# A change to a kernel

A Trainium2 kernel in Tile. Each change is traced through the code before it is run; then its result is given, and at the end why.

## The inputs

From the reference program:

~~~python
kernel_name = 'mk_cond_resid_d2_seqx_r8_4ef627'
~~~

The reference program's inputs, by name, type and shape:

~~~text
x: float32 [64, 32, 512]
itok_B_0_15: int32 [64]
itok_Bx16_0_63: int32 [64, 16]
itok_B_207_1644: int32 [64]
L0_cond_weights: float32 [16, 32, 32]
L1_cond_Wq: float32 [4096, 512]
L1_cond_Wk: float32 [1024, 512]
L1_cond_Wv: float32 [1024, 512]
L1_cond_Wo: float32 [512, 4096]
L1_cond_q_norm_w: float32 [128]
L1_cond_k_norm_w: float32 [128]
L1_cond_k_cache: float32 [64, 32, 8, 128]
L1_cond_v_cache: float32 [64, 32, 8, 128]
~~~

## The kernel

This version passes the check below. Parts that the changes do not touch are left out, as marked.

~~~python
import math
from contextlib import ExitStack
import numpy as np
import concourse.bass as bass
import concourse.tile as tile
from concourse import mybir
from concourse.masks import make_identity
from concourse._compat import with_exitstack
F32 = mybir.dt.float32
I32 = mybir.dt.int32
AF = mybir.ActivationFunctionType
ALU = mybir.AluOpType
AX = mybir.AxisListType
PSUM = bass.MemoryType.PSUM
DRAM = bass.MemoryType.DRAM
P = 128
B, S, HID = 64, 32, 512
D, HQ, HK = 128, 32, 8
REP = HQ // HK
PAGES, PSIZE, NPP = 64, 32, 16
L = NPP * PSIZE
LK = L + S
NCOND = 16
BT = P // S
NT = B // BT
NHH = 2
GH = HK // NHH
QH = GH * REP
KC = HID // P
VC = L // P
THETA = 10000.0
EPS = 1e-6
SCALE = 1.0 / math.sqrt(D)
NEG = -1e30
PSLOT = P // PSIZE
TWO_PI = 2.0 * math.pi
C1 = 6.28125
C2 = float((np.float32(TWO_PI - C1).view(np.uint32) & np.uint32(0xFFFFF000)).view(np.float32))
# ... lines 39 to 47 stand in the diff
    ctx: ExitStack,
    tc: tile.TileContext,
    x: bass.AP,
    cond: bass.AP,
    lens: bass.AP,
    lens_row: bass.AP,
    pages: bass.AP,
    pages_v: bass.AP,
    w_cond: bass.AP,
    wq: bass.AP,
    wk: bass.AP,
    wv: bass.AP,
    wo: bass.AP,
    qn_w: bass.AP,
    kn_w: bass.AP,
    kt: bass.AP,
    vc: bass.AP,
    inv_freq: bass.AP,
    out: bass.AP,
):
    nc = tc.nc
# ... lines 69 to 104 stand in the diff
    sin = const.tile([P, NT, HD], F32, tag="sin", name="sin")
# ... lines 106 to 122 stand in the diff
        nc.vector.scalar_tensor_tensor(red, turns, -C2, red, ALU.mult, ALU.add)
        nc.vector.scalar_tensor_tensor(red, turns, -C3, red, ALU.mult, ALU.add)
        nc.vector.tensor_scalar(red, red, PI_IN, -PI_IN, ALU.min, ALU.max)
        nc.scalar.activation(sin[:, t0:t1, :].rearrange("p t f -> p (t f)"), red, AF.Sin)
        nc.scalar.activation(turns, red, AF.Abs)
        nc.scalar.activation(
            cos[:, t0:t1, :].rearrange("p t f -> p (t f)"),
            turns,
            AF.Sin,
# ... lines 132 to 169 stand in the diff
    v_tab = [
        dram.tile([ZROW + 1, GH * (D + 1)], F32, tag=f"v_tab{hh}", name=f"v_tab{hh}")
        for hh in range(NHH)
    ]
    acc_d = [dram.tile([P, HID], F32, tag=f"acc_d{t}", name=f"acc_d{t}") for t in range(NT)]
    def run(exact):
        with ExitStack() as pools:
            steps_of(exact, pools)
    def steps_of(exact, pools):
        def pool(name, bufs, **kw):
            return pools.enter_context(
                tc.tile_pool(name=f"{name}_{int(exact)}", bufs=bufs, **kw)
            )
        wpool = pool("weights", 1)
        kv = pool("kv", 1 if exact else 2)
        act = pool("act", 2)
        work = pool("work", 2)
        small = pool("small", 4)
        if exact:
# ... lines 189 to 192 left out
        else:
            ps_s = pool("ps_s", 2, space=PSUM)
            ps_o = pool("ps_o", 2, space=PSUM)
            ps_p = pool("ps_p", BT, space=PSUM)
        uid = f"x{int(exact)}"
        v_bufs = [
            wpool.tile([P, VC, GH, D + 1], F32, tag=f"v{i}", name=f"v{i}_{uid}")
            for i in range(2)
        ]
        vn_bufs = [
            wpool.tile([P, GH, D + 1], F32, tag=f"vn{i}", name=f"vn{i}_{uid}")
# ... lines 204 to 210 stand in the diff
                src = wo[(hh * QH + g * REP) * D : (hh * QH + (g + 1) * REP) * D, :]
            else:
                src = (wk if kind == "k" else wv)[:, hh * GH * D : (hh + 1) * GH * D]
            t = wpool.tile(
                [P, 4, 512], F32, tag=f"w{kind}{g}", name=f"w{kind}{g}_{hh}_{uid}"
            )
            wt[kind, hh, g] = t
# ... lines 218 to 226 stand in the diff
                out=w_sel,
                out_offset=None,
                in_=w_cond,
                in_offset=bass.IndirectOffsetOnAxis(ap=cond_idx[:, t : t + 1], axis=0),
            )
            return w_sel
        def load_x(t):
            xt = work.tile([P, HID], F32, tag="acc", name=f"xt_{t}_{uid}", bufs=3)
            nc.sync.dma_start(xt, x[t * P : (t + 1) * P, :])
            return xt, load_cond_weights(t)
        last_k = []
# ... lines 238 to 244 stand in the diff
                    engines=[mybir.EngineType.SP],
                    min_val=0,
                    max_val=PAGES - 1,
                    skip_runtime_bounds_check_because="a block table names pages of the cache",
                )
            for j in range(NPP):
                ins = nc.sync.dma_start(
                    k_raw[:, j, :, :].rearrange("p g r -> p (g r)"),
                    kt[hh, bass.ds(page[j], 1)].rearrange("o d e -> (o d) e"),
                )
            last_k[:] = [ins.ins]
# ... lines 256 to 313 stand in the diff
                st.acc = work.tile([P, HID], F32, tag="acc", name=f"acc_{st.name}", bufs=3)
                nc.sync.dma_start(st.acc, acc_d[t])
                st.x1t = work.tile([P, KC, P], F32, tag="x1t", name=f"x1t_{st.name}", bufs=1)
# ... lines 317 to 332 stand in the diff
            pm = ps_p.tile([P, KC, P], F32, tag="pp", name=f"px1t_{st.name}")
            for c in range(KC):
                nc.tensor.transpose(pm[:, c, :], st.acc[:, c * P : (c + 1) * P], ident)
            st.x1t = work.tile([P, KC, P], F32, tag="x1t", name=f"x1t_{st.name}", bufs=1)
            nc.scalar.copy(st.x1t, pm)
            nc.sync.dma_start(x1t_d[st.t], st.x1t.rearrange("p c q -> p (c q)"))
        def rot_tables(st):
            st.rot = {}
            c, s = cos[:, st.t, :], sin[:, st.t, :]
            for name, w in norm_w.items():
                cw = work.tile(
                    [P, 2, HD],
                    F32,
                    tag=f"cw_{name}",
                    name=f"cw_{name}_{st.name}",
                    bufs=1,
                )
                sw = work.tile(
                    [P, 2, HD],
                    F32,
                    tag=f"sw_{name}",
                    name=f"sw_{name}_{st.name}",
                    bufs=1,
                )
                w1, w2 = w[:, 0:HD], w[:, HD:D]
                nc.gpsimd.tensor_tensor(cw[:, 0, :], w1, c, ALU.mult)
                nc.gpsimd.tensor_tensor(cw[:, 1, :], w2, c, ALU.mult)
                nc.vector.scalar_tensor_tensor(
                    sw[:, 0, :], w2, -1.0, s, ALU.mult, ALU.mult
                )
                nc.gpsimd.tensor_tensor(sw[:, 1, :], w1, s, ALU.mult)
                st.rot[name] = cw, sw
# ... lines 365 to 371 left out
        def norm_rope(st, pp, name, kind):
            cw, sw = st.rot[kind]
            p4 = pp.rearrange("p (h e f) -> p h e f", h=4, e=2)
            sq = work.tile([P, 4, D], F32, tag="w2", name=f"sq_{name}", bufs=1)
            nc.scalar.activation(
                sq.rearrange("p h d -> p (h d)"), pp, AF.Square, scale=1.0 / math.sqrt(D)
            )
            ms = small.tile([P, 4], F32, tag="ms", name=f"ms_{name}")
            nc.vector.tensor_reduce(ms, sq, AX.X, ALU.add)
            nc.vector.tensor_scalar_add(ms, ms, EPS)
            rs = small.tile([P, 4], F32, tag="rs", name=f"rs_{name}")
            nc.gpsimd.tensor_tensor(rs, ms, minus_half, ALU.pow)
            r = work.tile([P, 4, 2, HD], F32, tag="w1", name=f"rope_{name}")
            u = work.tile([P, 4, 2, HD], F32, tag="w2", name=f"ropeu_{name}", bufs=1)
            nc.vector.tensor_tensor(
                r.rearrange("p h e f -> p h (e f)"),
                pp.rearrange("p (h d) -> p h d", h=4),
                cw.rearrange("p e f -> p (e f)").unsqueeze(1).to_broadcast([P, 4, D]),
                ALU.mult,
            )
            for e in range(2):
                nc.vector.tensor_tensor(
                    u[:, :, e, :],
                    p4[:, :, 1 - e, :],
                    sw[:, e, :].unsqueeze(1).to_broadcast([P, 4, HD]),
                    ALU.mult,
                )
            nc.vector.tensor_tensor(r, r, u, ALU.add)
            rd = r.rearrange("p h e f -> p h (e f)")
            nc.vector.tensor_tensor(
                rd, rd, rs.unsqueeze(2).to_broadcast([P, 4, D]), ALU.mult
            )
            return rd
        def transposed(rd, name):
            pt = ps_p.tile([P, 4, P], F32, tag="pp", name=f"pt_{name}")
            for h in range(4):
# ... lines 408 to 414 stand in the diff
        def k_b(st):
            pt = transposed(st.k_rope, f"k_{st.name}")
            st.kn = act.tile([P, GH, P], F32, tag="kn", name=f"kn_{st.name}")
            nc.scalar.copy(st.kn, pt)
        def v_a(st):
            pp = project(st, wt["v", st.hh, 0], f"pp_v_{st.name}")
            st.vn = vn_bufs[st.n % 2]
            nc.scalar.copy(st.vn[:, :, 0:D], pp.rearrange("p (g d) -> p g d", g=GH))
        def q_a(st, g):
            name = f"q_{st.name}_{g}"
            pp = project(st, wt["q", st.hh, g], f"pp_{name}")
            st.qt[g] = norm_rope(st, pp, name, "q")
        def q_b(st, g):
            pt = transposed(st.qt[g], f"q_{st.name}_{g}")
            qt = act.tile([P, BT, REP, S], F32, tag=f"qt{g}", name=f"qt_{st.name}_{g}")
            nc.scalar.copy(
                qt.rearrange("p b h s -> p h b s"),
                pt.rearrange("p h (b s) -> p h b s", b=BT),
            )
            st.qt[g] = qt
        def out_proj(st):
            po = ps_p.tile([P, HID], F32, tag="pp", name=f"pout_{st.name}")
            for i in range(QH):
                nc.tensor.matmul(
                    po,
                    st.ot[:, i, :],
                    wt["o", st.hh, i // 4][:, i % 4, :],
                    start=(i == 0),
                    stop=(i == QH - 1),
                )
            nc.vector.tensor_tensor(st.acc, po, st.acc, ALU.add)
            if st.hh == 0:
# ... lines 447 to 461 stand in the diff
            def __init__(self, st, bt):
                self.st, self.bt = st, bt
                self.n = st.n * BT + bt
                self.name = f"{st.name}_{bt}"
                self.b = st.t * BT + bt
                self.k_raw = load_k(st.hh, self.b)
                self.k, self.pr = {}, {}
            def load_values(self):
                self.v_t = load_v(self.st.hh, self.b)
        def queries(ba, g):
            return ba.st.qt[g][:, ba.bt].rearrange("p h s -> p (h s)")
        def head_keys(ba, g):
            k = work.tile([P, NPP, PSIZE], F32, tag="kh", name=f"kh_{ba.name}_{g}", bufs=4)
            nc.vector.tensor_copy(k, ba.k_raw[:, :, g, :])
            ba.k[g] = k.rearrange("p j r -> p (j r)")
        def scores(ba, g):
            ps = ps_s.tile([P, VC, P], F32, tag="ps", name=f"ps_{ba.name}_{g}")
            for c in range(VC):
                nc.tensor.matmul(
                    ps[:, c, :],
                    ba.k[g][:, c * P : (c + 1) * P],
                    queries(ba, g),
                    start=True,
                    stop=True,
                )
            pr = work.tile([P, VC, P], F32, tag="pr", name=f"pr_{ba.name}_{g}", bufs=3)
            nc.scalar.activation(pr, ps, AF.Exp, scale=SCALE)
            ba.pr[g] = pr
        def new_scores(st):
            ps = ps_p.tile([P, GH, P], F32, tag="pp", name=f"psn_{st.name}")
            for g in range(GH):
                for bt in range(BT):
                    own = slice(bt * S, (bt + 1) * S)
                    nc.tensor.matmul(
                        ps[own, g, :],
                        st.kn[:, g, own],
                        st.qt[g][:, bt].rearrange("p h s -> p (h s)"),
                        start=True,
                        stop=True,
                    )
            st.pn = work.tile([P, GH, P], F32, tag="pn", name=f"pn_{st.name}", bufs=1)
            nc.scalar.activation(st.pn, ps, AF.Exp, scale=SCALE)
        def new_values(st, g0):
            if g0 == 0:
                st.nv = work.tile(
                    [P, BT, GH, D + 1], F32, tag="nv", name=f"nv_{st.name}", bufs=1
                )
            pv = [
                ps_p.tile([P, 2, D + 1], F32, tag="pp", name=f"pnv_{st.name}_{g0}_{bt}")
                for bt in range(BT)
            ]
            for i in range(2):
                for bt in range(BT):
                    own = slice(bt * S, (bt + 1) * S)
                    nc.tensor.matmul(
                        pv[bt][:, i, :],
                        st.pn[own, g0 + i, :],
                        st.vn[own, g0 + i, :],
                        start=True,
                        stop=True,
                    )
            for bt in range(BT):
                nc.scalar.copy(st.nv[:, bt, g0 : g0 + 2, :], pv[bt])
        def values(ba, g):
            if g % 2 == 0:
                ba.po = ps_o.tile([P, 2, D + 1], F32, tag="po", name=f"po_{ba.name}_{g}")
            for c in range(VC):
                nc.tensor.matmul(
                    ba.po[:, g % 2, :],
                    ba.pr[g][:, c, :],
                    ba.v_t[:, c, g, :],
                    start=(c == 0),
                    stop=(c == VC - 1),
                )
            if g == 0:
                ba.o = work.tile([P, GH, D], F32, tag="o", name=f"o_{ba.name}", bufs=1)
            if g % 2:
                both = slice(g - 1, g + 1)
                t = ba.st.nv[:, ba.bt, both, :]
                nc.vector.tensor_tensor(t, ba.po, t, ALU.add)
                rd = rden[:, ba.n, both]
                nc.vector.reciprocal(rd, t[:, :, D])
                nc.vector.tensor_tensor(
                    ba.o[:, both, :],
                    t[:, :, 0:D],
                    rd.unsqueeze(2).to_broadcast([P, 2, D]),
                    ALU.mult,
                )
        def turn(ba):
            nc.vector.transpose(
                ba.st.ot[:, :, ba.bt * S : (ba.bt + 1) * S],
                ba.o.rearrange("p g (j d) -> p (g j) d", d=S),
            )
        def exact_batch(ba, key_no):
            st, bt = ba.st, ba.bt
            ba.load_values()
            vn_b = kv.tile([S, GH, D + 1], F32, tag="vn_b", name=f"vn_b_{ba.name}")
            nc.gpsimd.dma_start(vn_b, st.vn[bt * S : (bt + 1) * S, :, :])
            mask = kv.tile([P, LK], F32, tag="mask", name=f"mask_{ba.name}")
            nc.vector.tensor_scalar(
                mask, key_no, lens_all[:, ba.b : ba.b + 1], NEG, ALU.is_ge, ALU.mult
            )
            for g in range(GH):
                name = f"{ba.name}_{g}"
# ... lines 566 to 570 left out
                nc.tensor.matmul(
                    ps[:, L:LK],
                    q,
                    st.kn[:, g, bt * S : (bt + 1) * S],
# ... lines 575 to 577 left out
                p = work.tile([P, LK], F32, tag="sm", name=f"sm_{name}")
                nm = small.tile([P, 1], F32, tag="nm", name=f"nm_{name}")
                nc.vector.tensor_tensor_reduce(
                    p, ps, mask, -SCALE, 3.0e38, ALU.add, ALU.min, nm
# ... lines 582 to 586 left out
                nc.vector.tensor_scalar(p, p, rd, None, ALU.mult)
                pt = ps_t.tile([P, VC, P], F32, tag="pt", name=f"ppt_{name}")
                for c in range(VC):
                    nc.tensor.transpose(pt[:, c, :], p[:, c * P : (c + 1) * P], ident)
                po = ps_o.tile([P, 2, P], F32, tag="po", name=f"po_{name}")
                nc.tensor.transpose(po[0:S, 1, :], p[:, L:LK], ident)
                pts = work.tile([P, VC + 1, P], F32, tag="pts", name=f"pts_{name}")
                nc.scalar.copy(pts[:, 0:VC, :], pt)
                nc.scalar.copy(pts[0:S, VC, :], po[0:S, 1, :])
                o = po[:, 0, :]
                for c in range(VC):
                    nc.tensor.matmul(
                        o, ba.v_t[:, c, g, 0:D], pts[:, c, :], start=(c == 0), stop=False
                    )
                nc.tensor.matmul(
                    o, vn_b[:, g, 0:D], pts[0:S, VC, :], start=False, stop=True
                )
                nc.vector.tensor_copy(
                    st.ot[:, g * REP : (g + 1) * REP, bt * S : (bt + 1) * S],
                    o.rearrange("p (h s) -> p h s", h=REP),
                )
        steps = [Step(n) for n in range(NHH * NT)]
        x_next = load_x(0)
        if exact:
            nc.gpsimd.memset(vn_bufs[0], 0.0)
            nc.gpsimd.memset(vn_bufs[1], 0.0)
            key_no = wpool.tile([P, LK], F32, tag="key_no", name="key_no")
            key_no_i = work.tile([P, LK], I32, tag="sm", name="key_no_i")
            nc.gpsimd.iota(key_no_i, pattern=[[1, LK]], base=0, channel_multiplier=0)
            nc.vector.tensor_copy(key_no, key_no_i)
            nc.vector.memset(key_no[:, L:LK], -1e9)
            for st in steps:
                if st.t == 0:
                    load_w("k", st.hh)
# ... lines 621 to 628 stand in the diff
                k_b(st)
                v_a(st)
                for g in range(GH):
                    q_a(st, g)
                    q_b(st, g)
                new_ot(st)
                for bt in range(BT):
# ... lines 636 to 695 stand in the diff
                    scores(this, g)
                    if slot == 0:
# ... lines 698 to 709 stand in the diff
                    if g == 1 and turned is not None:
                        turn(turned)
                    if later is not None:
# ... lines 713 to 720 stand in the diff
                if n < NHH * NT * BT:
                    later = Batch(steps[n // BT], n % BT)
        values(*valued)
        turn(turned)
        out_proj(steps[-1])
        rd = rden.rearrange("p n g -> p (n g)")
        good = work.tile([P, NHH * NT * BT * GH], F32, tag="w1", name="good")
        nc.vector.tensor_scalar(good, rd, DEN_LOW, None, ALU.is_ge)
        nc.vector.scalar_tensor_tensor(good, rd, DEN_HIGH, good, ALU.is_le, ALU.mult)
        count = small.tile([P, 1], F32, tag="ms", name="count")
        nc.vector.tensor_reduce(count, good, AX.X, ALU.add)
        ones = small.tile([P, 1], F32, tag="rs", name="ones")
        nc.vector.memset(ones, 1.0)
        pc = ps_p.tile([1, 1], F32, tag="pp", name="pcount")
        nc.tensor.matmul(pc, count, ones, start=True, stop=True)
        nc.vector.tensor_scalar(
            redo, pc, float(P * NHH * NT * BT * GH), None, ALU.not_equal
# ... lines 738 to 743 stand in the diff
def _laid_out(i):
    c = np.ascontiguousarray
    by_token = lambda a: c(np.repeat(a, S).reshape(NT, P).T)
    bt = i["itok_Bx16_0_63"]
    return {
        "x": c(i["x"]).reshape(B * S, HID),
        "cond": by_token(i["itok_B_0_15"]),
        "lens": by_token(i["itok_B_207_1644"]),
        "lens_row": c(i["itok_B_207_1644"]).reshape(1, B),
        "pages": c(bt),
        "pages_v": c(np.repeat(bt.reshape(B * VC, PSLOT), PSIZE, axis=1).T),
        "w_cond": c(i["L0_cond_weights"]).reshape(NCOND * S, S),
# ... lines 756 to 759 left out
        "qn_w": c(i["L1_cond_q_norm_w"]).reshape(1, D),
        "kn_w": c(i["L1_cond_k_norm_w"]).reshape(1, D),
        "kt": c(
            i["L1_cond_k_cache"]
            .reshape(PAGES, PSIZE, NHH, GH, D)
            .transpose(2, 0, 4, 3, 1)
        ).reshape(NHH, PAGES, D, GH * PSIZE),
        "vc": c(i["L1_cond_v_cache"]).reshape(PAGES * PSIZE * NHH, GH * D),
        "inv_freq": (THETA ** (-np.arange(0, D, 2) / D)).astype(np.float32).reshape(1, D // 2),
    }
def kernel(**inputs):
# ... lines 771 to 774 left out
    for name, a in _laid_out({k: np.asarray(v) for k, v in inputs.items()}).items():
        arrays[f"in_{name}_dram"] = a
        args.append(
            nc.dram_tensor(
                f"in_{name}_dram", a.shape, mybir.dt.from_np(a.dtype), kind="ExternalInput"
            ).ap()
        )
    args.append(nc.dram_tensor("out_0_dram", (B * S, HID), F32, kind="ExternalOutput").ap())
# ... lines 783 to 785 left out
    return r.results[0]["out_0_dram"].reshape(B, S, HID)
~~~

## The check

Each version is built for the chip and then run in the instruction-level simulator with its race detector on. The run must end, and the outputs must be finite and agree with the reference within bounds. A version can fail by a data race, a semaphore race, a deadlock, NaN or inf, wrong values, a read of memory that it has not written, or a refusal by the build. The simulator fills memory that was never written with NaN and refuses most reads of bytes that still belong to an earlier tile. Tile gives a tile its slot at its first write; tiles of one tag take their slots in the order in which the code first writes them, while other ready work may be reordered; a deadlock over slots is found when the kernel is built.

## Change 1, to the kernel above

~~~diff
--- before.py
+++ after.py
@@ -39,9 +39,10 @@
 C3 = TWO_PI - C1 - C2
 ROUND = 12582912.0
 PI_IN = 3.1415925
+ZROW = PAGES * PSIZE
+DIRECT = 2 * BT
 PIECES = PAGES * PSIZE // P
-ZROW = PAGES * PSIZE
-DIRECT = BT
+TRIG = 2
 DEN_LOW, DEN_HIGH = 1e-15, 1e15
 @with_exitstack
 def cond_resid_paged_attention_kernel(
@@ -69,36 +70,41 @@
     HD = D // 2
     const = ctx.enter_context(tc.tile_pool(name="const", bufs=1))
     dram = ctx.enter_context(tc.tile_pool(name="dram", bufs=1, space=DRAM))
+    whole = ExitStack()
+    whole.enter_context(
+        tc.manual_schedule(engines={mybir.EngineType.SP, mybir.EngineType.Pool})
+    )
+    opening = ExitStack()
+    opening.enter_context(tc.manual_schedule())
     cond_sb = const.tile([P, NT], I32, tag="cond", name="cond_sb")
     nc.sync.dma_start(cond_sb, cond)
+    lens_sb = const.tile([P, NT], I32, tag="lens", name="lens_sb")
+    nc.scalar.dma_start(lens_sb, lens)
+    freq = const.tile([P, HD], F32, tag="freq", name="freq")
+    nc.scalar.dma_start(freq, inv_freq.partition_broadcast(P))
+    norm_w = {}
+    for name, src in (("q", qn_w), ("k", kn_w)):
+        norm_w[name] = const.tile([P, D], F32, tag=f"norm_{name}", name=f"norm_{name}")
+        nc.scalar.dma_start(norm_w[name], src.partition_broadcast(P))
     pages_sb = const.tile([B, NPP], I32, tag="pages", name="pages_sb")
-    nc.sync.dma_start(pages_sb, pages)
-    pages_v_sb = const.tile([P, B * VC], I32, tag="pages_v", name="pages_v_sb")
-    nc.sync.dma_start(pages_v_sb, pages_v)
-    lens_sb = const.tile([P, NT], I32, tag="lens", name="lens_sb")
-    nc.sync.dma_start(lens_sb, lens)
+    nc.scalar.dma_start(pages_sb, pages)
     lens_all_i = const.tile([P, B], I32, tag="lens_all_i", name="lens_all_i")
-    nc.sync.dma_start(lens_all_i, lens_row.partition_broadcast(P))
+    nc.scalar.dma_start(lens_all_i, lens_row.partition_broadcast(P))
     part_i = const.tile([P, 1], I32, tag="part_i", name="part_i")
     nc.gpsimd.iota(part_i, pattern=[[0, 1]], base=0, channel_multiplier=1)
+    ident = const.tile([P, P], F32, tag="ident", name="ident")
+    make_identity(nc, ident)
     row_i = const.tile([P, 1], I32, tag="row_i", name="row_i")
     nc.vector.tensor_scalar(row_i, part_i, S - 1, None, ALU.bitwise_and)
     row = const.tile([P, 1], F32, tag="row", name="row")
     nc.vector.tensor_copy(row, row_i)
+    cond_idx = const.tile([P, NT], I32, tag="cond_idx", name="cond_idx")
+    nc.vector.tensor_scalar(cond_idx, cond_sb, float(S), row, ALU.mult, ALU.add)
     part = const.tile([P, 1], F32, tag="part", name="part")
     nc.vector.tensor_copy(part, part_i)
-    cond_idx = const.tile([P, NT], I32, tag="cond_idx", name="cond_idx")
-    nc.vector.tensor_scalar(cond_idx, cond_sb, float(S), row, ALU.mult, ALU.add)
-    ident = const.tile([P, P], F32, tag="ident", name="ident")
-    make_identity(nc, ident)
     v_idx = const.tile([P, B, VC], I32, tag="v_idx", name="v_idx")
-    valid = const.tile([P, B, VC], F32, tag="valid", name="valid")
-    v_row = const.tile([P, B * VC], I32, tag="v_row", name="v_row")
-    norm_w = {}
-    for name, src in (("q", qn_w), ("k", kn_w)):
-        w = const.tile([P, D], F32, tag=f"norm_{name}", name=f"norm_{name}")
-        norm_w[name] = w, src
-    freq = const.tile([P, HD], F32, tag="freq", name="freq")
+    valid = const.tile([P, DIRECT, VC], F32, tag="valid", name="valid")
+    v_row = const.tile([P, DIRECT * VC], I32, tag="v_row", name="v_row")
     pos = const.tile([P, NT], F32, tag="pos", name="pos")
     lens_all = const.tile([P, B], F32, tag="lens_all", name="lens_all")
     cos = const.tile([P, NT, HD], F32, tag="cos", name="cos")
@@ -106,17 +112,22 @@
     half_pi = const.tile([P, 1], F32, tag="half_pi", name="half_pi")
     minus_half = const.tile([P, GH], F32, tag="minus_half", name="minus_half")
     rden = const.tile([P, NHH * NT * BT, GH], F32, tag="rden", name="rden")
-    def angles(t0, t1, tmp):
-        n = (t1 - t0) * HD
-        ang, turns, red = (tmp[:, i, 0:n] for i in range(3))
-        for t in range(t0, t1):
-            nc.vector.tensor_scalar(
-                ang[:, (t - t0) * HD : (t - t0 + 1) * HD],
-                freq,
-                pos[:, t : t + 1],
-                None,
-                ALU.mult,
-            )
+    key_no = {}
+    def positions():
+        nc.vector.memset(half_pi, math.pi / 2)
+        nc.vector.memset(minus_half, -0.5)
+        nc.vector.tensor_copy(pos, lens_sb)
+        nc.vector.tensor_scalar(pos, pos, row, None, ALU.add)
+    def angles(t0, tmp):
+        t1 = t0 + TRIG
+        n = TRIG * HD
+        ang, turns, red = (tmp[:, i, :] for i in range(3))
+        nc.vector.tensor_tensor(
+            ang.rearrange("p (t f) -> p t f", f=HD),
+            freq.unsqueeze(1).to_broadcast([P, TRIG, HD]),
+            pos[:, t0:t1].unsqueeze(2).to_broadcast([P, TRIG, HD]),
+            ALU.mult,
+        )
         nc.vector.tensor_scalar(turns, ang, 1.0 / TWO_PI, ROUND, ALU.mult, ALU.add)
         nc.vector.tensor_scalar(turns, turns, ROUND, None, ALU.subtract)
         nc.vector.scalar_tensor_tensor(red, turns, -C1, ang, ALU.mult, ALU.add)
@@ -132,38 +143,34 @@
             bias=half_pi,
             scale=-1.0,
         )
-    def tables_a(tmp):
-        for name in norm_w:
-            w, src = norm_w[name]
-            nc.sync.dma_start(w, src.partition_broadcast(P))
-            norm_w[name] = w
-        nc.sync.dma_start(freq, inv_freq.partition_broadcast(P))
-        nc.vector.memset(half_pi, math.pi / 2)
-        nc.vector.memset(minus_half, -0.5)
-        nc.vector.tensor_copy(pos, lens_sb)
-        nc.vector.tensor_scalar(pos, pos, row, None, ALU.add)
-        angles(0, 1, tmp)
-    def gather_rows(at):
-        nc.vector.tensor_copy(lens_all, lens_all_i)
+    def keys_there(to, n):
         for c in range(VC):
-            key = const.tile([P, 1], F32, tag=f"key{c}", name=f"key{c}")
-            nc.vector.tensor_scalar_add(key, part, float(c * P))
-            nc.vector.tensor_scalar(valid[:, :, c], lens_all, key, None, ALU.is_gt)
+            nc.vector.tensor_scalar(to[:, :, c], lens_all[:, 0:n], key_no[c], None, ALU.is_gt)
+    def cached_rows(pages_at):
         row2 = const.tile([P, 1], F32, tag="row2", name="row2")
         nc.vector.tensor_scalar(row2, row, float(NHH), None, ALU.mult)
         nc.vector.tensor_scalar(
-            v_row, pages_v_sb, float(PSIZE * NHH), row2, ALU.mult, ALU.add
+            v_row,
+            pages_at[:, 0 : DIRECT * VC],
+            float(PSIZE * NHH),
+            row2,
+            ALU.mult,
+            ALU.add,
         )
+        nc.vector.tensor_copy(lens_all, lens_all_i)
+        for c in range(VC):
+            key_no[c] = const.tile([P, 1], F32, tag=f"key{c}", name=f"key{c}")
+            nc.vector.tensor_scalar_add(key_no[c], part, float(c * P))
+        keys_there(valid, DIRECT)
+    def table_rows(pages_at, there, at):
+        keys_there(there.rearrange("p (b c) -> p b c", c=VC), B)
         past = const.tile([P, 1], F32, tag="past", name="past")
         nc.vector.tensor_scalar_add(past, row, -float(ZROW))
-        nc.vector.tensor_scalar(at, pages_v_sb, float(PSIZE), past, ALU.mult, ALU.add)
-        nc.vector.tensor_tensor(at, at, valid.rearrange("p b c -> p (b c)"), ALU.mult)
+        nc.vector.tensor_scalar(at, pages_at, float(PSIZE), past, ALU.mult, ALU.add)
+        nc.vector.tensor_tensor(at, at, there, ALU.mult)
         nc.vector.tensor_scalar_add(
             v_idx.rearrange("p b c -> p (b c)"), at, float(ZROW)
         )
-    def tables_b(kv):
-        for t0, t1 in ((1, NT // 2), (NT // 2, NT)):
-            angles(t0, t1, kv.tile([P, 3, 8 * HD], F32, tag="k_t", name=f"trig{t0}"))
     x1t_d = [
         dram.tile([P, KC * P], F32, tag=f"x1t_d{t}", name=f"x1t_d{t}") for t in range(NT)
     ]
@@ -204,7 +211,7 @@
             for i in range(2)
         ]
         wt = {}
-        def load_w(kind, hh, g=0, eng=None):
+        def load_w(kind, hh, g=0):
             if kind == "q":
                 src = wq[:, (hh * QH + g * REP) * D : (hh * QH + (g + 1) * REP) * D]
             elif kind == "o":
@@ -218,9 +225,9 @@
             if kind == "o" and not exact:
                 src = src.rearrange("(h j p) e -> h p j e", h=REP, p=S)
                 for h in range(REP):
-                    (eng or nc.gpsimd).dma_start(t[h * S : (h + 1) * S, :, :], src[h])
+                    nc.sync.dma_start(t[h * S : (h + 1) * S, :, :], src[h])
                 return
-            (eng or nc.gpsimd).dma_start(t, src.rearrange("(c p) e -> p c e", p=P))
+            nc.sync.dma_start(t, src.rearrange("(c p) e -> p c e", p=P))
         def load_cond_weights(t):
             w_sel = work.tile([P, S], F32, tag="w_sel", name=f"w_sel_{t}_{uid}")
             nc.gpsimd.indirect_dma_start(
@@ -238,7 +245,7 @@
         def load_k(hh, b):
             k_raw = kv.tile([P, NPP, GH, PSIZE], F32, tag="k_t", name=f"k_t_{hh}_{b}_{uid}")
             with ExitStack() as order:
-                if last_k:
+                if exact and last_k:
                     order.enter_context(tc.issue_after(last_k[0]))
                 _, page = nc.values_load_multi_w_load_instructions(
                     pages_sb[b : b + 1, :],
@@ -256,58 +263,54 @@
             return k_raw
         def load_v(hh, b):
             v_t = v_bufs[b % 2]
-            if exact or hh or b >= DIRECT:
+            if not exact and not hh and b < DIRECT:
                 for c in range(VC):
+                    raw = work.tile([P, GH, D], F32, tag="raw", name=f"raw_{b}_{c}")
                     nc.gpsimd.indirect_dma_start(
-                        out=v_t[:, c, :, :].rearrange("p g d -> p (g d)"),
+                        out=raw.rearrange("p g d -> p (g d)"),
                         out_offset=None,
-                        in_=v_tab[hh],
+                        in_=vc,
                         in_offset=bass.IndirectOffsetOnAxis(
-                            ap=v_idx[:, b, c : c + 1], axis=0
+                            ap=v_row[:, b * VC + c : b * VC + c + 1], axis=0
                         ),
                     )
+                    ok = valid[:, b, c : c + 1]
+                    nc.vector.tensor_scalar(v_t[:, c, :, 0:D], raw, ok, None, ALU.mult)
+                    nc.vector.tensor_copy(v_t[:, c, :, D], ok.to_broadcast([P, GH]))
                 return v_t
-            raw = wpool.tile([P, VC, GH * D], F32, tag="wo3", name=f"raw_{b}")
             for c in range(VC):
                 nc.gpsimd.indirect_dma_start(
-                    out=raw[:, c, :],
+                    out=v_t[:, c, :, :].rearrange("p g d -> p (g d)"),
                     out_offset=None,
-                    in_=vc,
-                    in_offset=bass.IndirectOffsetOnAxis(
-                        ap=v_row[:, b * VC + c : b * VC + c + 1], axis=0
-                    ),
-                )
-                ok = valid[:, b, c : c + 1]
-                nc.vector.tensor_scalar(
-                    v_t[:, c, :, 0:D],
-                    raw[:, c, :].rearrange("p (g d) -> p g d", g=GH),
-                    ok,
-                    None,
-                    ALU.mult,
-                )
-                nc.vector.tensor_copy(v_t[:, c, :, D], ok.to_broadcast([P, GH]))
+                    in_=v_tab[hh],
+                    in_offset=bass.IndirectOffsetOnAxis(ap=v_idx[:, b, c : c + 1], axis=0),
+                )
             return v_t
+        staged = []
         def table_piece(hh, i):
-            st = work.tile([P, GH, D + 1], F32, tag="stage", name=f"tab{hh}_{i}", bufs=1)
-            nc.gpsimd.memset(st[:, :, D : D + 1], 1.0)
+            st = work.tile([P, GH, D + 1], F32, tag="raw", name=f"tab{hh}_{i}")
+            nc.vector.memset(st[:, :, D : D + 1], 1.0)
             nc.sync.dma_start(
                 st[:, :, 0:D],
                 vc.rearrange("(p k h) (g d) -> h k p g d", p=P, h=NHH, g=GH)[hh, i],
             )
+            staged.append((hh, i, st))
+        def store_piece():
+            hh, i, st = staged.pop()
             nc.sync.dma_start(
                 v_tab[hh][0:ZROW, :].rearrange("(p k) e -> k p e", p=P)[i],
                 st.rearrange("p g d -> p (g d)"),
             )
-            if i == 0:
-                zeros = work.tile([1, GH * (D + 1)], F32, tag="stage", name=f"zero{hh}", bufs=1)
-                nc.gpsimd.memset(zeros, 0.0)
-                nc.sync.dma_start(v_tab[hh][ZROW : ZROW + 1, :], zeros)
+        def zero_row(hh):
+            zeros = work.tile([1, GH * (D + 1)], F32, tag="raw", name=f"zeros{hh}")
+            nc.vector.memset(zeros, 0.0)
+            nc.sync.dma_start(v_tab[hh][ZROW : ZROW + 1, :], zeros)
         class Step:
             def __init__(self, n):
                 self.n, self.hh, self.t = n, n // NT, n % NT
                 self.name = f"{n}_{uid}"
                 self.qt = {}
-        def x1_a(st):
+        def x1_a(st, mix=True):
             nonlocal x_next
             t = st.t
             if st.hh:
@@ -317,16 +320,19 @@
                 nc.sync.dma_start(st.x1t.rearrange("p c q -> p (c q)"), x1t_d[t])
                 return
             st.acc, w_sel = x_next
-            bd = work.tile([P, P], F32, tag="bd", name=f"bd_{st.name}")
+            st.bd = bd = work.tile([P, P], F32, tag="bd", name=f"bd_{st.name}")
             nc.gpsimd.memset(bd, 0.0)
             for i in range(BT):
                 blk = slice(i * S, (i + 1) * S)
                 nc.vector.tensor_copy(bd[blk, blk], w_sel[blk, :])
+            if mix:
+                x1_c(st)
+            if t + 1 < NT and exact:
+                x_next = load_x(t + 1)
+        def x1_c(st):
             pm = ps_p.tile([P, 512], F32, tag="pp", name=f"pmix_{st.name}")
-            nc.tensor.matmul(pm, bd, st.acc, start=True, stop=True)
+            nc.tensor.matmul(pm, st.bd, st.acc, start=True, stop=True)
             nc.vector.tensor_tensor(st.acc, pm, st.acc, ALU.add)
-            if t + 1 < NT and (exact or t == 0):
-                x_next = load_x(t + 1)
         def x1_b(st):
             if st.hh:
                 return
@@ -408,7 +414,8 @@
                 nc.tensor.transpose(pt[:, h, :], rd[:, h, :], ident)
             return pt
         def k_a(st):
-            rot_tables(st)
+            if st.n or exact:
+                rot_tables(st)
             name = f"k_{st.name}"
             pp = project(st, wt["k", st.hh, 0], f"pp_{name}")
             st.k_rope = norm_rope(st, pp, name, "k")
@@ -447,15 +454,6 @@
                 nc.sync.dma_start(acc_d[st.t], st.acc)
             else:
                 nc.sync.dma_start(out[st.t * P : (st.t + 1) * P, :], st.acc)
-            if st.t == NT - 1 and st.hh + 1 < NHH:
-                for g in range(GH):
-                    load_w("o", st.hh + 1, g)
-        def next_half(st):
-            if st.t == NT - 1 and st.hh + 1 < NHH:
-                load_w("k", st.hh + 1)
-                load_w("v", st.hh + 1)
-                for g in range(GH):
-                    load_w("q", st.hh + 1, g)
         def new_ot(st):
             st.ot = act.tile([P, QH, P], F32, tag="ot", name=f"ot_{st.name}", bufs=1)
         class Batch:
@@ -621,8 +619,7 @@
                     load_w("v", st.hh)
                     for g in range(GH):
                         load_w("q", st.hh, g)
-                        if st.hh == 0:
-                            load_w("o", st.hh, g)
+                        load_w("o", st.hh, g)
                 x1_a(st)
                 x1_b(st)
                 k_a(st)
@@ -636,60 +633,93 @@
                     exact_batch(Batch(st, bt), key_no)
                 out_proj(st)
             return
-        load_w("k", 0, eng=nc.scalar)
-        load_w("v", 0, eng=nc.scalar)
-        for g in range(GH):
-            load_w("q", 0, g, eng=nc.scalar)
-        x1_a(steps[0])
-        x1_b(steps[0])
-        trig0 = kv.tile([P, 3, HD], F32, tag="k_t", name="trig0")
-        tables_a(trig0)
-        k_a(steps[0])
-        v_a(steps[0])
-        for i in range(2):
-            nc.vector.memset(vn_bufs[i][:, :, D : D + 1], 1.0)
-        k_b(steps[0])
-        q_a(steps[0], 0)
-        gather_rows(work.tile([P, B * VC], F32, tag="pr", name="at", bufs=3))
-        batch = Batch(steps[0], 0)
-        for g in range(GH):
-            head_keys(batch, g)
+        first, second = steps[0:2]
+        load_w("q", 0, 0)
+        load_w("k", 0)
+        load_w("v", 0)
+        batch = Batch(first, 0)
+        load_w("q", 0, 1)
+        load_w("q", 0, 2)
+        x_second = load_x(1)
+        load_w("q", 0, 3)
+        later = Batch(first, 1)
+        pages_at = work.tile([P, B * VC], I32, tag="pr", name="pages_at", bufs=3)
+        nc.scalar.dma_start(pages_at, pages_v)
+        positions()
+        x1_a(first, mix=False)
+        trig = work.tile([P, 3, TRIG * HD], F32, tag="trig", name="trig0", bufs=1)
+        angles(0, trig)
+        x1_c(first)
+        x1_b(first)
+        rot_tables(first)
+        nc.vector.memset(vn_bufs[0][:, :, D : D + 1], 1.0)
+        nc.vector.memset(vn_bufs[1][:, :, D : D + 1], 1.0)
+        q_a(first, 0)
+        cached_rows(pages_at)
+        k_a(first)
         batch.load_values()
-        later = Batch(steps[0], 1)
-        tables_b(kv)
-        for g in range(GH - 1):
-            load_w("o", 0, g, eng=nc.scalar)
-        for g in range(1, GH):
-            q_a(steps[0], g)
-            q_b(steps[0], g - 1)
-        q_b(steps[0], GH - 1)
+        head_keys(batch, 0)
+        head_keys(batch, 1)
+        v_a(first)
+        q_a(first, 1)
+        head_keys(batch, 2)
+        head_keys(batch, 3)
+        q_b(first, 0)
+        q_a(first, 2)
+        k_b(first)
+        rows_at = work.tile([P, 2, B * VC], F32, tag="pr", name="rows_at", bufs=3)
+        table_rows(pages_at, rows_at[:, 0, :], rows_at[:, 1, :])
+        scores(batch, 0)
+        q_b(first, 1)
+        later.load_values()
+        q_a(first, 3)
+        scores(batch, 1)
+        values(batch, 0)
+        x_next = x_second
+        x1_a(second)
+        q_b(first, 2)
+        scores(batch, 2)
+        x1_b(second)
+        head_keys(later, 0)
+        head_keys(later, 1)
+        v_a(second)
+        q_b(first, 3)
+        scores(batch, 3)
+        new_scores(first)
+        new_values(first, 0)
+        values(batch, 1)
+        new_values(first, 2)
+        head_keys(later, 2)
+        head_keys(later, 3)
+        values(batch, 2)
+        opening.close()
         def pieces(st):
-            return {
-                0: lambda: x1_a(st),
-                2: lambda: x1_b(st),
-                4: lambda: k_a(st),
-                5: lambda: v_a(st),
-                6: lambda: q_a(st, 0),
-                7: lambda: k_b(st),
-                8: lambda: q_a(st, 1),
-                9: lambda: q_b(st, 0),
-                10: lambda: q_a(st, 2),
-                11: lambda: q_b(st, 1),
-                12: lambda: q_a(st, 3),
-                13: lambda: q_b(st, 2),
-                15: lambda: q_b(st, 3),
+            do = {
+                0: (x1_a,),
+                2: (x1_b,),
+                3: (k_a,),
+                4: (k_b, (q_a, 0)),
+                5: ((q_a, 1),),
+                6: (v_a, (q_b, 0)),
+                8: ((q_a, 2), (q_b, 1)),
+                10: ((q_a, 3), (q_b, 2)),
+                13: ((q_b, 3),),
             }
-        for i in range(PIECES):
-            table_piece(0, i)
-        valued = turned = None
+            if st is second:
+                do[4] = (k_a, (q_a, 0))
+                do[6] = (k_b, (q_b, 0))
+            return do
+        valued, turned = (batch, GH - 1), batch
+        new_ot(first)
+        batch, later = later, Batch(first, 2)
+        x_next = load_x(2)
+        i_table = 0
         for st in steps:
-            new_ot(st)
-            fill = pieces(steps[st.n + 1]) if st.n + 1 < len(steps) else {}
-            next_half(st)
-            if st.n in range(4, 12):
-                table_piece(1, 2 * (st.n - 4))
-                table_piece(1, 2 * (st.n - 4) + 1)
-            for bt in range(BT):
+            if st.n:
+                new_ot(st)
+            ahead = steps[st.n + 1] if st.n + 1 < len(steps) else None
+            fill = pieces(ahead) if ahead else {}
+            for bt in range(0 if st.n else 1, BT):
                 this = batch
                 for g in range(GH):
                     slot = bt * GH + g
@@ -698,12 +728,38 @@
                         new_scores(st)
                     if slot in (1, 2):
                         new_values(st, 2 * (slot - 1))
-                    if slot == 3 and st.n:
+                    for piece in fill.get(slot, ()):
+                        if isinstance(piece, tuple):
+                            piece[0](ahead, piece[1])
+                        else:
+                            piece(ahead)
+                    if slot == 3:
                         out_proj(steps[st.n - 1])
-                    if slot == 6 and st.n + 2 < NT:
+                        if st.n < NT // TRIG:
+                            tmp = work.tile(
+                                [P, 3, TRIG * HD], F32, tag="trig", name=f"trig{st.n}", bufs=1
+                            )
+                            angles(st.n * TRIG, tmp)
+                    if slot == 6 and 0 < st.n and st.n + 2 < NT:
                         x_next = load_x(st.n + 2)
-                    if slot in fill:
-                        fill[slot]()
+                    for i in range(len(staged)):
+                        store_piece()
+                    if st.n < 2 and i_table < PIECES and g != 2:
+                        table_piece(0, i_table)
+                        i_table += 1
+                    if 4 <= st.n < 12 and slot in (5, 9):
+                        table_piece(1, 2 * (st.n - 4) + slot // 8)
+                    if st.n in (1, 12) and slot == 11:
+                        zero_row(st.n // 12)
+                    if st.n in (0, NT) and slot in (12, 13, 14, 15):
+                        load_w("o", st.hh, slot - 12)
+                    if st.t == NT - 2 and st.hh + 1 < NHH:
+                        if slot == 11:
+                            load_w("k", st.hh + 1)
+                            load_w("v", st.hh + 1)
+                        if slot in (12, 13):
+                            for i in range(2):
+                                load_w("q", st.hh + 1, 2 * (slot - 12) + i)
                     if valued is not None:
                         values(*valued)
                     valued = this, g
@@ -713,8 +769,6 @@
                         head_keys(later, g)
                         if g == 2:
                             later.load_values()
-                            if later.n == DIRECT - 1:
-                                load_w("o", 0, GH - 1)
                 turned = this
                 batch, later = later, None
                 n = st.n * BT + bt + 2
@@ -738,6 +792,7 @@
         )
     redo = const.tile([1, 1], I32, tag="redo", name="redo")
     run(False)
+    whole.close()
     again = nc.values_load(redo[0:1, 0:1])
     with tc.If(again > 0):
         run(True)
~~~

### Trace

1. The hunks, in order.
   - Constants: `DIRECT = 2 * BT` (8) and `TRIG = 2`.
   - Head: two `manual_schedule` contexts. Const loads move to the scalar queue; `valid` and `v_row` shrink to 8 batches; `pages_v_sb` goes.
   - `angles(t0, tmp)` now covers two rows of `cos`/`sin`. `tables_a`, `gather_rows` and `tables_b` become `positions`, `cached_rows` and `table_rows`.
   - `load_w`: always the sync queue. `load_k`: `issue_after` only when exact.
   - `load_v`, `table_piece`, `store_piece`, `zero_row`: tag `raw`, 2 slots, the `staged` list, DRAM `v_tab`.
   - `x1_a` is split with `x1_c`; `k_a` skips `rot_tables` for step 0; `out_proj` and `next_half` lose their weight loads.
   - Exact path: `load_w("o", ...)` for both halves.
   - Opening: step 0 and its batch 0 by hand, plus parts of step 1, with tags `pr`, `kh`, `w1`, `pp`, `trig`.
   - Main loop: new `pieces`, start at `bt` 1 for step 0, and new places for the tables, weights and `angles`. `whole.close()` follows `run(False)`.

2. Direct values. `v_row[:, b * VC + c]` with b = 7, c = 3 is column 31 of 32, and `valid[:, 7, 3]` is inside `[P, 8, VC]`. `cached_rows` writes both before `batch.load_values()`. In `table_rows`, `keys_there(there..., B)` writes all 256 columns of `rows_at[:, 0, :]`, and `key_no[c]` was filled by `cached_rows`. The exact path's local `key_no` belongs to `steps_of`, so it does not disturb the outer dictionary. These closures hold.

3. Is table 0 complete before it is read? Step 0 visits slots 4 to 15 and with `g != 2` loads 9 pieces. Step 1 loads 7 more at slots 0, 1, 3, 4, 5, 7, 8, making 16. The last is stored at slot 9 and `zero_row(0)` comes at slot 11. The first table read is batch 8, whose `load_values` is traced at step 1, slot 14 (`g == 2` of batch 7). Closed. Table 1: steps 4 to 11 give indices 0 to 15, with `zero_row(1)` at step 12, well before step 15 slot 14.

4. Can tag `raw` lock? A piece loaded at `g` = 1 is stored at `g` = 2 by `store_piece()`, before `later.load_values()` of that slot. No piece is loaded at `g` = 2. So no staged tile holds a slot across the four `raw` gathers, and each gather's slot is freed by the vector copies that follow it. No cycle.

5. Slots of the opening.
   - `k_t`: batches 0 and 1. `Batch(first, 2)` reuses batch 0's slot after its four `head_keys`.
   - `kh`: `head_keys(later, 0)` follows `scores(batch, 0)`, which frees slot 0.
   - `pr`: `pages_at`, `rows_at`, then scores 0, 1, 2, 3. Scores 1 takes the slot of `pages_at`, last read in `table_rows`; scores 2 takes that of `rows_at`; scores 3 takes that of scores 0, freed by `values(batch, 0)`.
   - `w1` (2 slots): `q_a(first, 0)`, `k_a`, then `q_a(first, 1)`, before `q_b(first, 0)`. Does this lock? The third tile is first written on VectorE. The transposes of `q_b(first, 0)` are on TensorE and wait only for the first rope, not for the third, so TensorE passes. `k_b(first)` after `q_a(first, 2)` has the same shape. No cycle is seen.

6. `acc`, 3 slots: rows 0, 1 and 2 are live before the loop. Row 3 is loaded at step 1, slot 6, after `out_proj(steps[0])` at slot 3. Closed. `x_next = load_x(2)` serves `x1_a` at step 1 slot 0.

7. Weights. `load_w("o", 0, ...)` at step 0 slots 12 to 15 precedes `out_proj` at step 1 slot 3. The second half's k, v and q loads come at step 14 slots 11 to 13, after its `q_a` at slot 10. The second half's o loads at step 16 follow `out_proj(steps[15])` at slot 3. Closed.

8. Who writes `cos[:, t, :]` before `rot_tables` reads it? The opening's `angles(0, trig)` writes rows 0 and 1. The loop's only other call is `angles(st.n * TRIG, tmp)` under `if slot == 3`. Step 0 starts at `bt` 1, so slot 3 is never visited there. The first loop call is at step 1 and writes rows 2 and 3.

9. When is row 2 read? At step 1, `ahead` is `steps[2]`, and `pieces` keeps `3: (k_a,)`. `k_a` runs `if st.n or exact: rot_tables(st)`, and that takes `c, s = cos[:, st.t, :], sin[:, st.t, :]` with `st.t` = 2. Both happen in slot 3. Which is first? The loop body puts `for piece in fill.get(slot, ()):` above `if slot == 3: out_proj(...) ... angles(...)`. So `nc.gpsimd.tensor_tensor(cw[:, 0, :], w1, c, ALU.mult)` is traced before any write of row 2.

10. Could scheduling rescue it? Tile derives its dependencies from traced accesses. With the read traced first, the later `angles(2, ...)` is the writer of a write-after-read pair and is ordered behind the read. Both `cos` and `sin` are affected.

11. Other rows. Step 2 reads row 3, written during step 1. Step 3 reads row 4, written at step 2 by `angles(4)`. Step 5 reads row 6, written at step 3. The last, row 15, is written at step 7. Step 0's `ahead` reads row 1 at slot 4, from the opening. Row 2 is the only one read too early.

12. What does the read return? `cos` and `sin` live in `const`, one slot each, and row 2 (64 floats per partition) was never written. The simulator's fill there is NaN. Were the read not refused, it would enter `cw`/`sw`, then the keys and queries of step 2. The later `redo` path would recompute the outputs with row 2 filled, but that comes after the unwritten read.

13. Weighing: the table, slot and weight questions closed. The read of row 2 of `cos` and `sin` at step 1 slot 3 precedes its only writer on every schedule. The forecast is a failure by a read of memory never written. NaN there is the same fault.

Verdict before the run: it reads memory that it has not written, or goes out of bounds (chance of passing: 4 in 100).

### Result

The version read memory that it had not written, or went out of bounds.

~~~text
RuntimeError: Attempt to read data for sbuf tensor sin_99 (id: 25) accessed memory that's uninitialized
~~~

## Trying a fix

Steps 8 to 10 found this fault: `sin_99` is the `sin` table, whose row 2 `rot_tables` reads in step 1, slot 3, ahead of `angles(2, tmp)`. A repair must trace that write before slot 3's pieces; slot 2 does so for every row pair.

~~~diff
--- before.py
+++ after.py
@@ -736,9 +736,9 @@
                     if slot == 3:
                         out_proj(steps[st.n - 1])
-                        if st.n < NT // TRIG:
-                            tmp = work.tile(
-                                [P, 3, TRIG * HD], F32, tag="trig", name=f"trig{st.n}", bufs=1
-                            )
-                            angles(st.n * TRIG, tmp)
+                    if slot == 2 and st.n < NT // TRIG:
+                        tmp = work.tile(
+                            [P, 3, TRIG * HD], F32, tag="trig", name=f"trig{st.n}", bufs=1
+                        )
+                        angles(st.n * TRIG, tmp)
                     if slot == 6 and 0 < st.n and st.n + 2 < NT:
                         x_next = load_x(st.n + 2)
~~~

Step 0 starts at slot 4, so it still skips `angles`. Steps 1 to 7 write rows 2 to 15 at slot 2, and step 1 now traces row 2 before `k_a` reads it at slot 3. No tile is added, and `trig` keeps one slot whose users stay in order. The risk left is a later race or value fault that the unwritten read hid; the printed tables and weights give no sign of one. Chance of passing: 86 in 100.

The patched version passed the check.

The run confirms that tracing `angles` at slot 2 clears the unwritten read and that the check meets no second fault; the patched version was not run on a chip. The patch cures the fault with one moved block and gives up no part of the change. By the code, placing the `angles` block above the loop over `fill.get(slot, ())` within slot 3 would also put the write first. Moving the `k_a` call to a slot after the write would do so too, so the "must" of the try is stricter than the rule.

## Why change 1 failed

The deciding rule is the check's: memory that was never written may as a rule not be read. Dependencies follow traced order, so a writer traced after its reader cannot supply it. Before the change, `tables_a` and `tables_b` traced every row ahead of the main loop.

By the code, a chip would be harmed too: step 2's rotation would use whatever bytes lay in row 2 (not run). The `redo` test looks at `rden`, the reciprocals of the denominators, alone, so finite wrong tables need not trigger it.

The trace in hindsight. Steps 8 to 10 decided it. The message names `sin`, while step 9 quoted the Pool read of `c`, which is `cos`. Row 2 of both tensors is unwritten there, and which read the simulator met first does not change the cause.

Step 1's "Const loads move to the scalar queue" has one exception: `nc.sync.dma_start(cond_sb, cond)` stays on the sync queue. Nothing turns on it here.

That the failing version reached the simulator already settled step 5's deadlock question for the build.

To carry over. When a table is filled piecewise inside a software-pipelined loop, find the first iteration that really reaches the fill (a shortened first trip may skip it), and check that no call that reads a piece is traced ahead of the call that writes it, within one slot as well as across slots.
